# A change to a kernel

A Trainium2 kernel in raw Bass. Each change is traced through the code before it is run; then its result is given, and at the end why.

## The inputs

The reference program's inputs, by name, type and shape:

~~~text
r_dense: float32 [2048, 13]
r_sparse_idx: int32 [2048, 26]
L0_rec_emb_tables: float32 [26, 12500, 64]
L0_rec_dw1: float32 [13, 64]
L0_rec_db1: float32 [64]
L0_rec_dw2: float32 [64, 64]
L0_rec_db2: float32 [64]
L0_rec_ow1: float32 [2079, 512]
L0_rec_ob1: float32 [512]
L0_rec_ow2: float32 [512, 256]
L0_rec_ob2: float32 [256]
L0_rec_ow3: float32 [256, 128]
L0_rec_ob3: float32 [128]
L0_rec_ow4: float32 [128, 1]
L0_rec_ob4: float32 [1]
~~~

## The kernel

This version passes the check below.

~~~python
from contextlib import ExitStack
import numpy as np
import concourse.bass as bass
from concourse import mybir
F32 = mybir.dt.float32
I32 = mybir.dt.int32
U32 = mybir.dt.uint32
ALU = mybir.AluOpType
ACT = mybir.ActivationFunctionType
P = 128
GROUPS = [(0, 4), (4, 8), (8, 12), (12, 13)]
HALVES = [(0, 8), (8, 13)]
BATCHES = [(0, 4), (4, 8), (8, 12), (12, 15), (15, 16)]
def kernel_body(
    nc: bass.Bass,
    dense_t: bass.AP,
    idx: bass.AP,
    first: bass.AP,
    table: bass.AP,
    dw1: bass.AP,
    dw2: bass.AP,
    ow1: bass.AP,
    ow1_pairs: bass.AP,
    ow2: bass.AP,
    ow3: bass.AP,
    ow4: bass.AP,
    biases: bass.AP,
    ident: bass.AP,
    out: bass.AP,
    V: int,
):
    ND, B = dense_t.shape
    D = dw1.shape[1]
    H1, H2, H3 = ow1.shape[1], ow2.shape[1], ow3.shape[1]
    TILES = B // P
    NF = idx.shape[2]
    NP = NF // 2
    SLOTS = NF + 1
    NDELTA = (SLOTS - 1) // 2
    NPAIR = SLOTS * NDELTA
    QUAD = 32
    PC = 3
    PR = ow1_pairs.shape[0] // PC
    M1, M2 = H1 // P, H2 // P
    CHUNK = 512
    RING = 4
    NG = len(GROUPS)
    N = max(b - a for a, b in BATCHES) * P
    SETS = P // QUAD
    HALF = QUAD // 2
    GCOLS = SETS * SLOTS
    assert PR * PC >= NPAIR + 1 and PR <= P and 2 * D == P and H3 == P and H1 == CHUNK and GROUPS[-1][1] == NP
    assert TILES == BATCHES[-1][1] == 16
    with ExitStack() as ctx:
        def sb(name, shape, dt=F32):
            return ctx.enter_context(nc.sbuf_tensor(name, shape, dt))
        def psum(name, shape):
            return ctx.enter_context(nc.psum_tensor(name, shape, F32))
        def sem(name):
            return ctx.enter_context(nc.semaphore(name))
        tr_ps = psum("tr_ps", [P, 2, CHUNK])
        gram_ps = psum("gram_ps", [P, SETS, CHUNK])
        l1_ps = [psum(f"l1_ps{i}", [P, CHUNK]) for i in range(2)]
        first_sb = sb("first_sb", [P, 2, NF], I32)
        idx_raw = sb("idx_raw", [P, TILES, NF], I32)
        wrap = sb("wrap", [P, TILES, NF])
        idx_f = sb("idx_f", [P, TILES, NF])
        rows = sb("rows", [P, TILES, NF], U32)
        emb = sb("emb", [P, RING, NP, 2 * D])
        feat = [sb(f"feat{i}", [P, NP, P]) for i in range(2)]
        slots = [sb(f"slots{i}", [D, QUAD, SETS, QUAD]) for i in range(2)]
        gram_c = sb("gram_c", [P, QUAD, SLOTS])
        gram_b = [sb(f"gram_b{i}", [P, SLOTS + NDELTA, QUAD]) for i in range(2)]
        pairs_b = [sb(f"pairs_b{i}", [P, PC * PR]) for i in range(2)]
        pairs = [sb(f"pairs{i}", [PR, PC, P]) for i in range(2)]
        dense_sb = sb("dense_sb", [ND, B])
        dense_h = sb("dense_h", [D, B])
        dense_e = sb("dense_e", [D, B])
        dw1_sb = sb("dw1_sb", [ND, D])
        dw2_sb = sb("dw2_sb", [D, D])
        w1_sb = sb("w1_sb", [P, NP, H1])
        w1d_sb = sb("w1d_sb", [D, H1])
        w1p_sb = sb("w1p_sb", [PR, PC, H1])
        w2_sb = sb("w2_sb", [P, M1, H2])
        w3_sb = sb("w3_sb", [P, M2, H3])
        w4_sb = sb("w4_sb", [P, 1])
        bias_sb = sb("bias_sb", [P, 6])
        ident_sb = sb("ident_sb", [P, P])
        h1 = [sb(f"h1_{i}", [P, H1]) for i in range(2)]
        h1t = [sb(f"h1t{i}", [P, M1, N]) for i in range(2)]
        h2 = sb("h2", [P, M2, N])
        h3 = sb("h3", [P, N])
        y = sb("y", [1, B])
        OB2, OB3, DB1, DB2, OB4 = 0, M2, M2 + 1, M2 + 2, M2 + 3
        first_in = sem("first_in")
        idx_in = sem("idx_in")
        dense_w_in = sem("dense_w_in")
        ident_in = sem("ident_in")
        w1_in = [sem(f"w1_in{n}") for n in range(NG)]
        w1x_in = sem("w1x_in")
        w234_in = sem("w234_in")
        gathered = [[sem(f"gathered{r}_{n}") for n in range(NG)] for r in range(RING)]
        out_stored = sem("out_stored")
        idx_step = sem("idx_step")
        rows_in = sem("rows_in")
        consts_in = sem("consts_in")
        dense1_done = sem("dense1_done")
        dense2_done = sem("dense2_done")
        dense_h_ready = sem("dense_h_ready")
        dense_e_ready = sem("dense_e_ready")
        transposed = sem("transposed")
        feat_act = sem("feat_act")
        feat_dve = sem("feat_dve")
        dense_slot = sem("dense_slot")
        slots_act = sem("slots_act")
        slots_dve = sem("slots_dve")
        gram_done = sem("gram_done")
        gram_act = sem("gram_act")
        gram_dve = sem("gram_dve")
        gram_turned = sem("gram_turned")
        gram_ext = sem("gram_ext")
        pairs_picked = sem("pairs_picked")
        pairs_turned = sem("pairs_turned")
        pairs_in = sem("pairs_in")
        l1_done = sem("l1_done")
        h1_ready = sem("h1_ready")
        h1_turned = sem("h1_turned")
        h1t_ready = sem("h1t_ready")
        l2_done = sem("l2_done")
        l3_done = sem("l3_done")
        l4_done = sem("l4_done")
        upper_out = sem("upper_out")
        w1_dram = ow1[D:D + NP * P, :].rearrange("(k p) n -> p k n", p=P)
        block = ctx.enter_context(nc.Block())
        LOOP = TILES - 1
        def stage(t):
            b, s = divmod(t - 6, 4)
            return (b, s) if b >= 0 else (None, None)
        def upper_cols(b):
            return (BATCHES[b][1] - BATCHES[b][0]) * P
        def features_of(t):
            if t == 12:
                return [(11, 0, 14), (12, 0, 5)]
            if t == 13:
                return [(12, 5, 14), (13, 0, 10)]
            return [(t - 1, 0, 14)] if t >= 1 else []
        @block.sync
        def _(sp):
            sp.dma_start(first_sb[:], first).then_inc(first_in, 16)
            sp.dma_start(ident_sb[:], ident).then_inc(ident_in, 16)
            for n, (a, b) in enumerate(GROUPS):
                sp.dma_start(w1_sb[:, a:b, :], w1_dram[:, a:b, :]).then_inc(w1_in[n], 16)
            sp.dma_start(w1d_sb[:], ow1[0:D, :]).then_inc(w1x_in, 16)
            sp.dma_start(w1p_sb[:], ow1_pairs.rearrange("(c r) n -> r c n", r=PR)).then_inc(w1x_in, 16)
            sp.dma_start(w2_sb[:], ow2.rearrange("(k p) n -> p k n", p=P)).then_inc(w234_in, 16)
            sp.dma_start(w3_sb[:], ow3.rearrange("(k p) n -> p k n", p=P)).then_inc(w234_in, 16)
            sp.dma_start(w4_sb[:], ow4).then_inc(w234_in, 16)
            for b, (a, e) in enumerate(BATCHES):
                sp.wait_ge(upper_out, 4 * b + 4)
                sp.dma_start(out[a * P:e * P, :].rearrange("b o -> o b"), y[:, a * P:e * P]).then_inc(out_stored, 16)
            sp.wait_ge(out_stored, 16 * len(BATCHES))
        @block.gpsimd
        def _(pool):
            for t in range(TILES):
                pool.wait_ge(rows_in, min(t, 1) + 1)
                if t >= 3:
                    pool.wait_ge(transposed, (t - 3) * NG + 2)
                for n, (a, b) in enumerate(GROUPS):
                    for c in range(2 * a, 2 * b):
                        pool.indirect_dma_start(
                            out=emb[:, t % RING, c // 2, c % 2 * D:(c % 2 + 1) * D], out_offset=None, in_=table,
                            in_offset=bass.IndirectOffsetOnAxis(ap=rows[:, t, c:c + 1], axis=0),
                        ).then_inc(gathered[t % RING][n], 16)
        @block.vector
        def _(dve):
            step = 0
            for a, b in ((0, 1), (1, TILES)):
                if a == 0:
                    dve.wait_ge(first_in, 16)
                    r = first_sb[:, 1:2, :]
                else:
                    dve.wait_ge(idx_in, 16)
                    r = idx_raw[:, a:b, :]
                w, f = wrap[:, a:b, :], idx_f[:, a:b, :]
                base = first_sb[:, 0:1, :].to_broadcast([P, b - a, NF])
                nc.vector.tensor_scalar(w, r, 0.0, float(V), ALU.is_lt, ALU.mult).then_inc(idx_step, 1)
                dve.wait_ge(idx_step, step + 1)
                nc.vector.scalar_tensor_tensor(out=f, in0=r, scalar=float(-V), in1=w,
                                               op0=ALU.max, op1=ALU.add).then_inc(idx_step, 1)
                dve.wait_ge(idx_step, step + 2)
                nc.vector.scalar_tensor_tensor(out=rows[:, a:b, :], in0=f, scalar=float(V - 1), in1=base,
                                               op0=ALU.min, op1=ALU.add).then_inc(rows_in, 1)
                step += 2
            for i in range(2):
                nc.vector.memset(slots[i][:, :, :, SLOTS:QUAD], 0.0).then_inc(consts_in, 1)
                nc.vector.memset(pairs_b[i][:, NPAIR:NPAIR + 1], 1.0).then_inc(consts_in, 1)
                nc.vector.memset(pairs_b[i][:, NPAIR + 1:PC * PR], 0.0).then_inc(consts_in, 1)
            dve.wait_ge(dense_w_in, 4 * 16)
            def evac_features(t, n):
                a, b = GROUPS[n]
                src = tr_ps[:, n % 2, 0:(b - a) * P].rearrange("p (k c) -> p k c", c=P)
                dve.wait_ge(transposed, t * NG + n + 1)
                nc.vector.tensor_copy(feat[t % 2][:, a:b, :], src).then_inc(feat_dve, 1)
            def odd_slots(t, h):
                a, b = HALVES[h]
                src = feat[t % 2][D:P, a:b, :].rearrange("p k (c i) -> p i c k", i=QUAD)
                dve.wait_ge(feat_act, 2 * t + h + 1)
                dve.wait_ge(feat_dve, 2 * t + h + 1)
                nc.vector.tensor_copy(slots[t % 2][:, :, :, NP + a:NP + b], src).then_inc(slots_dve, 1)
            def pairs_copy(t):
                dve.wait_ge(pairs_turned, t + 1)
                nc.vector.tensor_copy(pairs[t % 2][:], tr_ps[0:PR, 0, 0:PC * P].rearrange(
                    "p (c b) -> p c b", b=P)).then_inc(pairs_in, 1)
            def hidden1_turn(t):
                dve.wait_ge(h1_turned, t + 1)
                b = sum(t >= e for _, e in BATCHES)
                c = (t - BATCHES[b][0]) * P
                nc.vector.tensor_copy(h1t[b % 2][:, :, c:c + P],
                                      l1_ps[t % 2][:].rearrange("p (m b) -> p m b", b=P)).then_inc(h1t_ready, 1)
            def gram_copies(t, half):
                dve.wait_ge(gram_done, 2 * t + half + 1)
                for q in (2, 3):
                    src = gram_ps[q * QUAD:(q + 1) * QUAD, :, q * SLOTS:q * SLOTS + (SETS - 1) * GCOLS + SLOTS]
                    src = bass.AP(tensor=src.tensor, offset=src.offset,
                                  ap=[src.ap[0], [CHUNK, SETS], [GCOLS, SETS], [1, SLOTS]])
                    last = nc.vector.tensor_copy(
                        gram_c[q * QUAD:(q + 1) * QUAD, half * HALF:(half + 1) * HALF, :].rearrange(
                            "p (k r) g -> p k r g", r=SETS), src)
                last.then_inc(gram_dve, 1)
            def turn_gram(t):
                dve.wait_ge(gram_act, 2 * t + 2)
                dve.wait_ge(gram_dve, 2 * t + 2)
                if t >= 2:
                    dve.wait_ge(pairs_picked, t - 1)
                nc.vector.transpose(gram_b[t % 2][:, 0:SLOTS, :],
                                    gram_c[:].rearrange("p i g -> p g i")).then_inc(gram_turned, 1)
            def hidden2(b):
                n = upper_cols(b)
                dve.wait_ge(l2_done, 2 * b + 2)
                nc.vector.tensor_scalar(h2[:, 1, 0:n], tr_ps[:, 1, 0:n], bias_sb[:, OB2 + 1:OB2 + 2], 0.0,
                                        ALU.add, ALU.max).then_inc(upper_out, 1)
            for t in range(LOOP):
                if stage(t - 1)[1] == 1:
                    hidden2(stage(t - 1)[0])
                if t >= 2:
                    gram_copies(t - 2, 1)
                evac_features(t, 1)
                if t >= 2:
                    turn_gram(t - 2)
                if 3 <= t <= 12:
                    hidden1_turn(t - 3)
                evac_features(t, 3)
                if t >= 2:
                    pairs_copy(t - 2)
                if t >= 1:
                    gram_copies(t - 1, 0)
                odd_slots(t, 0)
                odd_slots(t, 1)
                if t in (12, 13):
                    hidden1_turn(t - 2)
            gram_copies(13, 1)
            turn_gram(13)
            hidden1_turn(12)
            gram_copies(14, 0)
            gram_copies(14, 1)
            turn_gram(14)
            evac_features(15, 1)
            pairs_copy(13)
            pairs_copy(14)
            hidden1_turn(13)
            evac_features(15, 3)
            odd_slots(15, 0)
            odd_slots(15, 1)
            hidden1_turn(14)
            hidden2(2)
            gram_copies(15, 0)
            gram_copies(15, 1)
            turn_gram(15)
            hidden2(3)
            pairs_copy(15)
            hidden1_turn(15)
            hidden2(4)
        @block.scalar
        def _(act):
            act.dma_start(idx_raw[:], idx).then_inc(idx_in, 16)
            act.dma_start(bias_sb[:], biases).then_inc(dense_w_in, 16)
            act.dma_start(dense_sb[:], dense_t).then_inc(dense_w_in, 16)
            act.dma_start(dw1_sb[:], dw1).then_inc(dense_w_in, 16)
            act.dma_start(dw2_sb[:], dw2).then_inc(dense_w_in, 16)
            act.wait_ge(dense_w_in, 4 * 16)
            for c in range(B // CHUNK):
                cols = slice(c * CHUNK, (c + 1) * CHUNK)
                act.wait_ge(dense1_done, c + 1)
                nc.scalar.activation(dense_h[:, cols], gram_ps[0:D, c, :], ACT.Relu,
                                     bias=bias_sb[0:D, DB1:DB1 + 1]).then_inc(dense_h_ready, 1)
            for c in range(B // CHUNK):
                cols = slice(c * CHUNK, (c + 1) * CHUNK)
                act.wait_ge(dense2_done, c + 1)
                nc.scalar.activation(dense_e[:, cols], gram_ps[0:D, c, :], ACT.Relu,
                                     bias=bias_sb[0:D, DB2:DB2 + 1]).then_inc(dense_e_ready, 1)
            act.wait_ge(dense_e_ready, B // CHUNK)
            def evac_features(t, n):
                a, b = GROUPS[n]
                src = tr_ps[:, n % 2, 0:(b - a) * P].rearrange("p (k c) -> p k c", c=P)
                act.wait_ge(transposed, t * NG + n + 1)
                nc.scalar.copy(feat[t % 2][:, a:b, :], src).then_inc(feat_act, 1)
            def even_slots(t, h):
                a, b = HALVES[h]
                src = feat[t % 2][0:D, a:b, :].rearrange("p k (c i) -> p i c k", i=QUAD)
                act.wait_ge(feat_act, 2 * t + h + 1)
                act.wait_ge(feat_dve, 2 * t + h + 1)
                nc.scalar.copy(slots[t % 2][:, :, :, a:b], src).then_inc(slots_act, 1)
            def gram_copies(t, half):
                act.wait_ge(gram_done, 2 * t + half + 1)
                for q in (0, 1):
                    src = gram_ps[q * QUAD:(q + 1) * QUAD, :, q * SLOTS:q * SLOTS + (SETS - 1) * GCOLS + SLOTS]
                    src = bass.AP(tensor=src.tensor, offset=src.offset,
                                  ap=[src.ap[0], [CHUNK, SETS], [GCOLS, SETS], [1, SLOTS]])
                    last = nc.scalar.copy(
                        gram_c[q * QUAD:(q + 1) * QUAD, half * HALF:(half + 1) * HALF, :].rearrange(
                            "p (k r) g -> p k r g", r=SETS), src)
                last.then_inc(gram_act, 1)
            def pick_pairs(t):
                act.wait_ge(gram_turned, t + 1)
                g = gram_b[t % 2]
                nc.scalar.copy(g[:, SLOTS:SLOTS + NDELTA, SLOTS - NDELTA:SLOTS],
                               g[:, 0:NDELTA, SLOTS - NDELTA:SLOTS]).then_inc(gram_ext, 1)
                act.wait_ge(gram_ext, t + 1)
                flat = g[:].rearrange("p g f -> p (g f)")
                src = bass.AP(tensor=flat.tensor, offset=flat.offset + QUAD,
                              ap=[flat.ap[0], [QUAD + 1, SLOTS], [QUAD, NDELTA]])
                nc.scalar.copy(pairs_b[t % 2][:, 0:NPAIR].rearrange("p (s d) -> p s d", d=NDELTA), src).then_inc(
                    pairs_picked, 1)
            def hidden1(t):
                act.wait_ge(l1_done, t + 1)
                nc.scalar.activation(h1[t % 2][:], l1_ps[t % 2][:], ACT.Relu).then_inc(h1_ready, 1)
            def hidden2(b):
                n = upper_cols(b)
                act.wait_ge(l2_done, 2 * b + 1)
                nc.scalar.activation(h2[:, 0, 0:n], tr_ps[:, 1, 0:n], ACT.Relu,
                                     bias=bias_sb[:, OB2:OB2 + 1]).then_inc(upper_out, 1)
            def hidden3(b):
                n = upper_cols(b)
                act.wait_ge(l3_done, b + 1)
                nc.scalar.activation(h3[:, 0:n], tr_ps[:, 1, 0:n], ACT.Relu,
                                     bias=bias_sb[:, OB3:OB3 + 1]).then_inc(upper_out, 1)
            def result(b):
                n, c = upper_cols(b), BATCHES[b][0] * P
                act.wait_ge(l4_done, b + 1)
                nc.scalar.activation(y[0:1, c:c + n], tr_ps[0:1, 1, 0:n], ACT.Identity,
                                     bias=bias_sb[0:1, OB4:OB4 + 1]).then_inc(upper_out, 1)
            def dense_slots(t):
                nc.scalar.copy(slots[t % 2][:, :, :, NF], dense_e[:, t * P:(t + 1) * P].rearrange(
                    "p (c i) -> p i c", i=QUAD)).then_inc(dense_slot, 1)
            for t in range(LOOP):
                b, s = stage(t - 1)
                if s == 0:
                    hidden2(b)
                elif s == 2:
                    hidden3(b)
                elif s == 3:
                    result(b)
                if t >= 2:
                    gram_copies(t - 2, 1)
                evac_features(t, 0)
                evac_features(t, 2)
                if t >= 2:
                    pick_pairs(t - 2)
                if t >= 1:
                    gram_copies(t - 1, 0)
                dense_slots(t)
                even_slots(t, 0)
                even_slots(t, 1)
                if t >= 2:
                    hidden1(t - 2)
            gram_copies(13, 1)
            pick_pairs(13)
            gram_copies(14, 0)
            gram_copies(14, 1)
            pick_pairs(14)
            hidden2(2)
            evac_features(15, 0)
            hidden1(13)
            hidden1(14)
            evac_features(15, 2)
            dense_slots(15)
            even_slots(15, 0)
            even_slots(15, 1)
            gram_copies(15, 0)
            hidden3(2)
            result(2)
            gram_copies(15, 1)
            hidden2(3)
            pick_pairs(15)
            hidden1(15)
            hidden3(3)
            result(3)
            hidden2(4)
            hidden3(4)
            result(4)
        @block.tensor
        def _(pe):
            pe.wait_ge(dense_w_in, 4 * 16)
            for c in range(B // CHUNK):
                nc.tensor.matmul(gram_ps[0:D, c, :], dw1_sb[:], dense_sb[:, c * CHUNK:(c + 1) * CHUNK],
                                 start=True, stop=True).then_inc(dense1_done, 1)
            for c in range(B // CHUNK):
                pe.wait_ge(dense_h_ready, c + 1)
                nc.tensor.matmul(gram_ps[0:D, c, :], dw2_sb[:], dense_h[:, c * CHUNK:(c + 1) * CHUNK],
                                 start=True, stop=True).then_inc(dense2_done, 1)
            pe.wait_ge(ident_in, 16)
            pe.wait_ge(consts_in, 6)
            pe.wait_ge(dense_e_ready, B // CHUNK)
            def transposes(t, n):
                a, b = GROUPS[n]
                if 2 * t + n // 2 > 0:
                    pe.wait_ge((feat_act, feat_dve)[n % 2], 2 * t + n // 2)
                if n == 0 and t >= 3:
                    pe.wait_ge(pairs_in, min(t - 2, 13))
                if n == 1 and stage(t - 1)[0] is not None:
                    pe.wait_ge(upper_out, 4 * stage(t - 1)[0] + stage(t - 1)[1] + 1)
                pe.wait_ge(gathered[t % RING][n], (t // RING + 1) * 32 * (b - a))
                for k in range(a, b):
                    last = nc.tensor.transpose(tr_ps[:, n % 2, (k - a) * P:(k - a + 1) * P], emb[:, t % RING, k, :],
                                               ident_sb[:])
                last.then_inc(transposed, 1)
            def turn_pairs(t, evacuated):
                pe.wait_ge(feat_act, evacuated)
                if t >= 1:
                    pe.wait_ge(pairs_in, t)
                pe.wait_ge(pairs_picked, t + 1)
                for c in range(PC):
                    mm = nc.tensor.transpose(tr_ps[0:PR, 0, c * P:(c + 1) * P],
                                             pairs_b[t % 2][:, c * PR:(c + 1) * PR], ident_sb[:])
                mm.then_inc(pairs_turned, 1)
            def gram(t, half):
                if half == 0:
                    pe.wait_ge(dense_slot, t + 1)
                    pe.wait_ge(slots_act, 2 * t + 2)
                    pe.wait_ge(slots_dve, 2 * t + 2)
                if 2 * t + half > 0:
                    pe.wait_ge(gram_act, 2 * t + half)
                    pe.wait_ge(gram_dve, 2 * t + half)
                for i in range(half * HALF, (half + 1) * HALF):
                    k, r = i % HALF // SETS, i % SETS
                    mm = nc.tensor.matmul(gram_ps[:, k, r * GCOLS:(r + 1) * GCOLS], slots[t % 2][:, i].rearrange("p c f -> p (c f)"),
                                          slots[t % 2][:, i, :, 0:SLOTS],
                                          start=True, stop=True)
                mm.then_inc(gram_done, 1)
            def features1(t, a, b):
                for n in range(a, b):
                    if n == 0:
                        if t == 0:
                            pe.wait_ge(w1x_in, 32)
                            for w in w1_in:
                                pe.wait_ge(w, 16)
                        if t >= 2:
                            pe.wait_ge(h1t_ready, t - 1)
                        nc.tensor.matmul(l1_ps[t % 2][:], dense_e[:, t * P:(t + 1) * P], w1d_sb[:],
                                         start=True, stop=False)
                    else:
                        if n in (1, 9):
                            pe.wait_ge(feat_act, 2 * t + 1 + n // 9)
                            pe.wait_ge(feat_dve, 2 * t + 1 + n // 9)
                        nc.tensor.matmul(l1_ps[t % 2][:], feat[t % 2][:, n - 1, :], w1_sb[:, n - 1, :],
                                         start=False, stop=False)
            def pairs1(t):
                pe.wait_ge(pairs_in, t + 1)
                for c in range(PC):
                    mm = nc.tensor.matmul(l1_ps[t % 2][:], pairs[t % 2][:, c, :], w1p_sb[:, c, :],
                                          start=False, stop=c == PC - 1)
                mm.then_inc(l1_done, 1)
            def turn_hidden1(t):
                pe.wait_ge(h1_ready, t + 1)
                for m in range(M1):
                    mm = nc.tensor.transpose(l1_ps[t % 2][:, m * P:(m + 1) * P], h1[t % 2][:, m * P:(m + 1) * P],
                                             ident_sb[:])
                mm.then_inc(h1_turned, 1)
            def upper(b, s, newest):
                n = upper_cols(b)
                pe.wait_ge(feat_dve, 2 * newest + 2)
                if b + s > 0:
                    pe.wait_ge(upper_out, 4 * b + s)
                if s == 0:
                    pe.wait_ge(h1t_ready, BATCHES[b][1])
                    if b == 0:
                        pe.wait_ge(w234_in, 48)
                if s in (0, 1):
                    for k in range(M1):
                        mm = nc.tensor.matmul(tr_ps[:, 1, 0:n], w2_sb[:, k, s * P:(s + 1) * P], h1t[b % 2][:, k, 0:n],
                                              start=(k == 0), stop=(k == M1 - 1))
                    mm.then_inc(l2_done, 1)
                elif s == 2:
                    for k in range(M2):
                        mm = nc.tensor.matmul(tr_ps[:, 1, 0:n], w3_sb[:, k, :], h2[:, k, 0:n],
                                              start=(k == 0), stop=(k == M2 - 1))
                    mm.then_inc(l3_done, 1)
                else:
                    nc.tensor.matmul(tr_ps[0:1, 1, 0:n], w4_sb[:], h3[:, 0:n], start=True, stop=True).then_inc(l4_done, 1)
            for t in range(LOOP - 1):
                transposes(t, 0)
                transposes(t, 1)
                if 3 <= t <= 12:
                    turn_hidden1(t - 3)
                transposes(t, 2)
                transposes(t, 3)
                if t >= 1:
                    gram(t - 1, 0)
                if t >= 2:
                    turn_pairs(t - 2, 2 * t + 2)
                    pairs1(t - 2)
                for n, (u, a, b) in enumerate(features_of(t)):
                    if n == 0:
                        features1(u, a, a + 5)
                        gram(t - 1, 1)
                        features1(u, a + 5, b)
                    else:
                        turn_hidden1(t - 2)
                        features1(u, a, b)
                if stage(t)[0] is not None:
                    upper(*stage(t), t)
            transposes(14, 0)
            transposes(14, 1)
            transposes(14, 2)
            transposes(14, 3)
            gram(13, 0)
            turn_pairs(12, 30)
            pairs1(12)
            features1(13, 10, 14)
            gram(13, 1)
            turn_hidden1(12)
            features1(14, 0, 7)
            gram(14, 0)
            features1(14, 7, 14)
            gram(14, 1)
            upper(2, 0, 14)
            transposes(15, 0)
            transposes(15, 1)
            turn_pairs(13, 31)
            pairs1(13)
            turn_pairs(14, 31)
            pairs1(14)
            turn_hidden1(13)
            features1(15, 0, 9)
            pe.wait_ge(pairs_in, 15)
            transposes(15, 2)
            transposes(15, 3)
            features1(15, 9, 14)
            turn_hidden1(14)
            upper(2, 1, 15)
            gram(15, 0)
            upper(2, 2, 15)
            upper(2, 3, 15)
            gram(15, 1)
            upper(3, 0, 15)
            upper(3, 1, 15)
            turn_pairs(15, 32)
            pairs1(15)
            upper(3, 2, 15)
            turn_hidden1(15)
            upper(3, 3, 15)
            for s in range(4):
                upper(4, s, 15)
def pair_rows(slots, deltas, emb_of_slot):
    n = len(emb_of_slot)
    number = {}
    for f in range(n):
        for g in range(f + 1, n):
            number[f, g] = len(number)
    order = []
    for s in range(slots):
        for d in range(1, deltas + 1):
            f, g = emb_of_slot[s], emb_of_slot[(s + d) % slots]
            order.append(number[min(f, g), max(f, g)])
    return order
def kernel(**inputs):
    import numpy as _np
    import concourse.bacc as _bacc
    from concourse import mybir as _mybir
    from concourse.bass_utils import run_bass_kernel_spmd as _run
    x = {k.removeprefix("L0_rec_"): _np.asarray(v) for k, v in inputs.items()}
    NF, V, D = x["emb_tables"].shape
    B = x["r_dense"].shape[0]
    NP, SLOTS = NF // 2, NF + 1
    tiles = B // P
    idx = x["r_sparse_idx"].reshape(tiles, P, NF).transpose(1, 0, 2)
    emb_of_slot = [2 * k + 1 for k in range(NP)] + [2 * k + 2 for k in range(NP)] + [0]
    ow1_pairs = _np.zeros((3 * 118, x["ow1"].shape[1]), _np.float32)
    ow1_pairs[0:351] = x["ow1"][SLOTS * D:][_np.array(pair_rows(SLOTS, NF // 2, emb_of_slot))]
    ow1_pairs[351] = x["ob1"]
    biases = _np.zeros((P, 6), _np.float32)
    biases[:, 0:2] = x["ob2"].reshape(2, P).T
    biases[:, 2] = x["ob3"]
    biases[0:D, 3] = x["db1"]
    biases[0:D, 4] = x["db2"]
    biases[0, 5] = x["ob4"][0]
    base = _np.tile(_np.arange(NF, dtype=_np.int32) * V, (P, 1))
    arrays = {
        "dense_t_dram": x["r_dense"].T,
        "idx_dram": idx,
        "first_dram": _np.stack([base, idx[:, 0]], axis=1),
        "table_dram": x["emb_tables"].reshape(NF * V, D),
        "dw1_dram": x["dw1"],
        "dw2_dram": x["dw2"],
        "ow1_dram": x["ow1"],
        "ow1_pairs_dram": ow1_pairs,
        "ow2_dram": x["ow2"],
        "ow3_dram": x["ow3"],
        "ow4_dram": x["ow4"],
        "biases_dram": biases,
        "ident_dram": _np.eye(P, dtype=_np.float32),
    }
    arrays = {k: _np.ascontiguousarray(v) for k, v in arrays.items()}
    nc = _bacc.Bacc("TRN2", target_bir_lowering=False, num_devices=1)
    args = [nc.dram_tensor(k, a.shape, _mybir.dt.from_np(a.dtype), kind="ExternalInput").ap()
            for k, a in arrays.items()]
    args.append(nc.dram_tensor("out_dram", (B, 1), F32, kind="ExternalOutput").ap())
    kernel_body(nc, *args, V)
    r = _run(nc, [arrays], core_ids=[0])
    return r.results[0]["out_dram"]
~~~

## The check

Each version is built for the chip and then run in the instruction-level simulator with its race detector on. The run must end, and the outputs must be finite and agree with the reference within bounds. A version can fail by a data race, a semaphore race, a deadlock, NaN or inf, wrong values, a read of memory that it has not written, or a refusal by the build. The simulator fills memory that was never written with NaN and refuses most reads of bytes that still belong to an earlier tile. The race detector takes semaphore waits and drains, with what follows from them, as order. Queue order serves between TensorE's matmuls and transposes, except in the row-tile case below; on another engine it does not order a compute instruction's write after an earlier compute instruction's read, whatever the distance. It also counts as data races, when nothing orders them, two engines on one PSUM bank and 32-partition quadrant, reads included; two matmuls from different row tiles of one tiling mode into one bank and quadrant; and two Pool instructions in which different Q7 cores both read or both write the same 16 partitions, the cores being counted from each operand's start partition. A wait on an engine's compute instruction covers its earlier compute instructions. Most reads of SBUF or PSUM bytes last written under another tensor's name are refused, padding included.

## Change 1, to the kernel above

~~~diff
--- before.py
+++ after.py
@@ -9,7 +9,6 @@
 ACT = mybir.ActivationFunctionType
 P = 128
 GROUPS = [(0, 4), (4, 8), (8, 12), (12, 13)]
-HALVES = [(0, 8), (8, 13)]
 BATCHES = [(0, 4), (4, 8), (8, 12), (12, 15), (15, 16)]
 def kernel_body(
     nc: bass.Bass,
@@ -68,7 +67,7 @@
         rows = sb("rows", [P, TILES, NF], U32)
         emb = sb("emb", [P, RING, NP, 2 * D])
         feat = [sb(f"feat{i}", [P, NP, P]) for i in range(2)]
-        slots = [sb(f"slots{i}", [D, QUAD, SETS, QUAD]) for i in range(2)]
+        slots = [sb(f"slots{i}", [P, HALF, SETS, QUAD]) for i in range(2)]
         gram_c = sb("gram_c", [P, QUAD, SLOTS])
         gram_b = [sb(f"gram_b{i}", [P, SLOTS + NDELTA, QUAD]) for i in range(2)]
         pairs_b = [sb(f"pairs_b{i}", [P, PC * PR]) for i in range(2)]
@@ -138,12 +137,10 @@
             return (b, s) if b >= 0 else (None, None)
         def upper_cols(b):
             return (BATCHES[b][1] - BATCHES[b][0]) * P
+        LEAD = {8: 3, 9: 6, 10: 9, 11: 12, 12: 14}
         def features_of(t):
-            if t == 12:
-                return [(11, 0, 14), (12, 0, 5)]
-            if t == 13:
-                return [(12, 5, 14), (13, 0, 10)]
-            return [(t - 1, 0, 14)] if t >= 1 else []
+            behind = (t - 1, LEAD.get(t - 1, 0), 14)
+            return [behind, (t, 0, LEAD[t])] if t in LEAD else [behind]
         @block.sync
         def _(sp):
             sp.dma_start(first_sb[:], first).then_inc(first_in, 16)
@@ -201,12 +198,13 @@
                 src = tr_ps[:, n % 2, 0:(b - a) * P].rearrange("p (k c) -> p k c", c=P)
                 dve.wait_ge(transposed, t * NG + n + 1)
                 nc.vector.tensor_copy(feat[t % 2][:, a:b, :], src).then_inc(feat_dve, 1)
-            def odd_slots(t, h):
-                a, b = HALVES[h]
-                src = feat[t % 2][D:P, a:b, :].rearrange("p k (c i) -> p i c k", i=QUAD)
-                dve.wait_ge(feat_act, 2 * t + h + 1)
-                dve.wait_ge(feat_dve, 2 * t + h + 1)
-                nc.vector.tensor_copy(slots[t % 2][:, :, :, NP + a:NP + b], src).then_inc(slots_dve, 1)
+            def odd_slots(t):
+                dve.wait_ge(feat_act, 2 * t + 2)
+                dve.wait_ge(feat_dve, 2 * t + 2)
+                for h in range(2):
+                    src = feat[t % 2][D:P].rearrange("p k (c h j) -> p h j c k", h=2, j=HALF)[:, h]
+                    last = nc.vector.tensor_copy(slots[t % 2][h * D:(h + 1) * D, :, :, NP:2 * NP], src)
+                last.then_inc(slots_dve, 1)
             def pairs_copy(t):
                 dve.wait_ge(pairs_turned, t + 1)
                 nc.vector.tensor_copy(pairs[t % 2][:], tr_ps[0:PR, 0, 0:PC * P].rearrange(
@@ -219,13 +217,14 @@
                                       l1_ps[t % 2][:].rearrange("p (m b) -> p m b", b=P)).then_inc(h1t_ready, 1)
             def gram_copies(t, half):
                 dve.wait_ge(gram_done, 2 * t + half + 1)
+                if half == 0 and t >= 1:
+                    dve.wait_ge(gram_turned, t)
                 for q in (2, 3):
-                    src = gram_ps[q * QUAD:(q + 1) * QUAD, :, q * SLOTS:q * SLOTS + (SETS - 1) * GCOLS + SLOTS]
-                    src = bass.AP(tensor=src.tensor, offset=src.offset,
-                                  ap=[src.ap[0], [CHUNK, SETS], [GCOLS, SETS], [1, SLOTS]])
-                    last = nc.vector.tensor_copy(
-                        gram_c[q * QUAD:(q + 1) * QUAD, half * HALF:(half + 1) * HALF, :].rearrange(
-                            "p (k r) g -> p k r g", r=SETS), src)
+                    rows_q = slice(q * QUAD, (q + 1) * QUAD)
+                    src = gram_ps[rows_q, :, 0:SETS * GCOLS].rearrange(
+                        "p (h k) (r c g) -> p h k r c g", h=2, r=SETS, c=SETS)[:, :, :, :, q, :]
+                    dst = gram_c[rows_q].rearrange("p (h w k r) g -> p h w k r g", h=2, w=2, k=2)[:, :, half]
+                    last = nc.vector.tensor_copy(dst, src)
                 last.then_inc(gram_dve, 1)
             def turn_gram(t):
                 dve.wait_ge(gram_act, 2 * t + 2)
@@ -239,7 +238,7 @@
                 dve.wait_ge(l2_done, 2 * b + 2)
                 nc.vector.tensor_scalar(h2[:, 1, 0:n], tr_ps[:, 1, 0:n], bias_sb[:, OB2 + 1:OB2 + 2], 0.0,
                                         ALU.add, ALU.max).then_inc(upper_out, 1)
-            for t in range(LOOP):
+            for t in range(LOOP - 1):
                 if stage(t - 1)[1] == 1:
                     hidden2(stage(t - 1)[0])
                 if t >= 2:
@@ -247,36 +246,41 @@
                 evac_features(t, 1)
                 if t >= 2:
                     turn_gram(t - 2)
-                if 3 <= t <= 12:
+                if 3 <= t <= 8:
                     hidden1_turn(t - 3)
                 evac_features(t, 3)
                 if t >= 2:
                     pairs_copy(t - 2)
                 if t >= 1:
                     gram_copies(t - 1, 0)
-                odd_slots(t, 0)
-                odd_slots(t, 1)
-                if t in (12, 13):
+                odd_slots(t)
+                if t >= 8:
                     hidden1_turn(t - 2)
+            gram_copies(12, 1)
+            turn_gram(12)
+            gram_copies(13, 0)
             gram_copies(13, 1)
+            evac_features(14, 1)
             turn_gram(13)
+            evac_features(14, 3)
+            pairs_copy(12)
+            odd_slots(14)
             hidden1_turn(12)
+            pairs_copy(13)
             gram_copies(14, 0)
+            hidden2(2)
             gram_copies(14, 1)
             turn_gram(14)
             evac_features(15, 1)
-            pairs_copy(13)
             pairs_copy(14)
             hidden1_turn(13)
             evac_features(15, 3)
-            odd_slots(15, 0)
-            odd_slots(15, 1)
+            odd_slots(15)
             hidden1_turn(14)
-            hidden2(2)
             gram_copies(15, 0)
+            hidden2(3)
             gram_copies(15, 1)
             turn_gram(15)
-            hidden2(3)
             pairs_copy(15)
             hidden1_turn(15)
             hidden2(4)
@@ -304,21 +308,23 @@
                 src = tr_ps[:, n % 2, 0:(b - a) * P].rearrange("p (k c) -> p k c", c=P)
                 act.wait_ge(transposed, t * NG + n + 1)
                 nc.scalar.copy(feat[t % 2][:, a:b, :], src).then_inc(feat_act, 1)
-            def even_slots(t, h):
-                a, b = HALVES[h]
-                src = feat[t % 2][0:D, a:b, :].rearrange("p k (c i) -> p i c k", i=QUAD)
-                act.wait_ge(feat_act, 2 * t + h + 1)
-                act.wait_ge(feat_dve, 2 * t + h + 1)
-                nc.scalar.copy(slots[t % 2][:, :, :, a:b], src).then_inc(slots_act, 1)
+            def even_slots(t):
+                act.wait_ge(feat_act, 2 * t + 2)
+                act.wait_ge(feat_dve, 2 * t + 2)
+                for h in range(2):
+                    src = feat[t % 2][0:D].rearrange("p k (c h j) -> p h j c k", h=2, j=HALF)[:, h]
+                    last = nc.scalar.copy(slots[t % 2][h * D:(h + 1) * D, :, :, 0:NP], src)
+                last.then_inc(slots_act, 1)
             def gram_copies(t, half):
                 act.wait_ge(gram_done, 2 * t + half + 1)
+                if half == 0 and t >= 1:
+                    act.wait_ge(gram_turned, t)
                 for q in (0, 1):
-                    src = gram_ps[q * QUAD:(q + 1) * QUAD, :, q * SLOTS:q * SLOTS + (SETS - 1) * GCOLS + SLOTS]
-                    src = bass.AP(tensor=src.tensor, offset=src.offset,
-                                  ap=[src.ap[0], [CHUNK, SETS], [GCOLS, SETS], [1, SLOTS]])
-                    last = nc.scalar.copy(
-                        gram_c[q * QUAD:(q + 1) * QUAD, half * HALF:(half + 1) * HALF, :].rearrange(
-                            "p (k r) g -> p k r g", r=SETS), src)
+                    rows_q = slice(q * QUAD, (q + 1) * QUAD)
+                    src = gram_ps[rows_q, :, 0:SETS * GCOLS].rearrange(
+                        "p (h k) (r c g) -> p h k r c g", h=2, r=SETS, c=SETS)[:, :, :, :, q, :]
+                    dst = gram_c[rows_q].rearrange("p (h w k r) g -> p h w k r g", h=2, w=2, k=2)[:, :, half]
+                    last = nc.scalar.copy(dst, src)
                 last.then_inc(gram_act, 1)
             def pick_pairs(t):
                 act.wait_ge(gram_turned, t + 1)
@@ -350,9 +356,11 @@
                 nc.scalar.activation(y[0:1, c:c + n], tr_ps[0:1, 1, 0:n], ACT.Identity,
                                      bias=bias_sb[0:1, OB4:OB4 + 1]).then_inc(upper_out, 1)
             def dense_slots(t):
-                nc.scalar.copy(slots[t % 2][:, :, :, NF], dense_e[:, t * P:(t + 1) * P].rearrange(
-                    "p (c i) -> p i c", i=QUAD)).then_inc(dense_slot, 1)
-            for t in range(LOOP):
+                src = dense_e[:, t * P:(t + 1) * P].rearrange("p (c h j) -> p h j c", h=2, j=HALF)
+                for h in range(2):
+                    last = nc.scalar.copy(slots[t % 2][h * D:(h + 1) * D, :, :, NF], src[:, h])
+                last.then_inc(dense_slot, 1)
+            for t in range(LOOP - 1):
                 b, s = stage(t - 1)
                 if s == 0:
                     hidden2(b)
@@ -369,32 +377,39 @@
                 if t >= 1:
                     gram_copies(t - 1, 0)
                 dense_slots(t)
-                even_slots(t, 0)
-                even_slots(t, 1)
+                even_slots(t)
                 if t >= 2:
                     hidden1(t - 2)
+            gram_copies(12, 1)
+            pick_pairs(12)
+            gram_copies(13, 0)
             gram_copies(13, 1)
+            result(1)
+            evac_features(14, 0)
+            evac_features(14, 2)
+            dense_slots(14)
+            even_slots(14)
+            hidden1(12)
             pick_pairs(13)
+            hidden1(13)
             gram_copies(14, 0)
+            hidden2(2)
             gram_copies(14, 1)
+            hidden3(2)
             pick_pairs(14)
-            hidden2(2)
             evac_features(15, 0)
-            hidden1(13)
+            result(2)
             hidden1(14)
             evac_features(15, 2)
             dense_slots(15)
-            even_slots(15, 0)
-            even_slots(15, 1)
+            even_slots(15)
+            hidden2(3)
             gram_copies(15, 0)
-            hidden3(2)
-            result(2)
             gram_copies(15, 1)
-            hidden2(3)
             pick_pairs(15)
-            hidden1(15)
             hidden3(3)
             result(3)
+            hidden1(15)
             hidden2(4)
             hidden3(4)
             result(4)
@@ -436,16 +451,18 @@
             def gram(t, half):
                 if half == 0:
                     pe.wait_ge(dense_slot, t + 1)
-                    pe.wait_ge(slots_act, 2 * t + 2)
-                    pe.wait_ge(slots_dve, 2 * t + 2)
+                    pe.wait_ge(slots_act, t + 1)
+                    pe.wait_ge(slots_dve, t + 1)
                 if 2 * t + half > 0:
                     pe.wait_ge(gram_act, 2 * t + half)
                     pe.wait_ge(gram_dve, 2 * t + half)
-                for i in range(half * HALF, (half + 1) * HALF):
-                    k, r = i % HALF // SETS, i % SETS
-                    mm = nc.tensor.matmul(gram_ps[:, k, r * GCOLS:(r + 1) * GCOLS], slots[t % 2][:, i].rearrange("p c f -> p (c f)"),
-                                          slots[t % 2][:, i, :, 0:SLOTS],
-                                          start=True, stop=True)
+                for j in range(half * HALF // 2, (half + 1) * HALF // 2):
+                    for h in range(2):
+                        x = slots[t % 2][h * D:(h + 1) * D, j]
+                        bank, r = 2 * h + j // SETS % 2, j % SETS
+                        mm = nc.tensor.matmul(gram_ps[:, bank, r * GCOLS:(r + 1) * GCOLS],
+                                              x.rearrange("p c f -> p (c f)"), x[:, :, 0:SLOTS],
+                                              start=True, stop=True)
                 mm.then_inc(gram_done, 1)
             def features1(t, a, b):
                 for n in range(a, b):
@@ -500,7 +517,7 @@
             for t in range(LOOP - 1):
                 transposes(t, 0)
                 transposes(t, 1)
-                if 3 <= t <= 12:
+                if 3 <= t <= 8:
                     turn_hidden1(t - 3)
                 transposes(t, 2)
                 transposes(t, 3)
@@ -509,35 +526,42 @@
                 if t >= 2:
                     turn_pairs(t - 2, 2 * t + 2)
                     pairs1(t - 2)
-                for n, (u, a, b) in enumerate(features_of(t)):
-                    if n == 0:
-                        features1(u, a, a + 5)
-                        gram(t - 1, 1)
-                        features1(u, a + 5, b)
-                    else:
-                        turn_hidden1(t - 2)
-                        features1(u, a, b)
+                if 1 <= t <= 12:
+                    u, a, b = features_of(t)[0]
+                    features1(u, a, min(a + 5, b))
+                    gram(t - 1, 1)
+                    features1(u, min(a + 5, b), b)
+                if t >= 8:
+                    if t == 13:
+                        gram(12, 1)
+                    turn_hidden1(t - 2)
+                for u, a, b in features_of(t)[1:]:
+                    features1(u, a, b)
                 if stage(t)[0] is not None:
                     upper(*stage(t), t)
+            features1(13, 0, 14)
+            gram(13, 0)
+            gram(13, 1)
             transposes(14, 0)
             transposes(14, 1)
             transposes(14, 2)
             transposes(14, 3)
-            gram(13, 0)
             turn_pairs(12, 30)
             pairs1(12)
-            features1(13, 10, 14)
-            gram(13, 1)
             turn_hidden1(12)
-            features1(14, 0, 7)
+            features1(14, 0, 8)
+            turn_pairs(13, 30)
+            pairs1(13)
+            features1(14, 8, 14)
             gram(14, 0)
-            features1(14, 7, 14)
+            upper(2, 0, 14)
+            upper(2, 1, 14)
             gram(14, 1)
-            upper(2, 0, 14)
+            upper(2, 2, 14)
             transposes(15, 0)
+            upper(2, 3, 14)
+            pe.wait_ge(upper_out, 12)
             transposes(15, 1)
-            turn_pairs(13, 31)
-            pairs1(13)
             turn_pairs(14, 31)
             pairs1(14)
             turn_hidden1(13)
@@ -545,20 +569,17 @@
             pe.wait_ge(pairs_in, 15)
             transposes(15, 2)
             transposes(15, 3)
+            turn_hidden1(14)
             features1(15, 9, 14)
-            turn_hidden1(14)
-            upper(2, 1, 15)
+            upper(3, 0, 15)
             gram(15, 0)
-            upper(2, 2, 15)
-            upper(2, 3, 15)
+            upper(3, 1, 15)
             gram(15, 1)
-            upper(3, 0, 15)
-            upper(3, 1, 15)
+            upper(3, 2, 15)
+            upper(3, 3, 15)
             turn_pairs(15, 32)
             pairs1(15)
-            upper(3, 2, 15)
             turn_hidden1(15)
-            upper(3, 3, 15)
             for s in range(4):
                 upper(4, s, 15)
 def pair_rows(slots, deltas, emb_of_slot):
~~~

### Trace

1. Hunks in order.
- `HALVES` removed.
- `slots` becomes [128,16,4,32]; two halves of 64 partitions.
- `features_of` uses `LEAD`; `l1_ps`, `feat`.
- DVE `odd_slots`: two copies, one `slots_dve` increment.
- DVE `gram_copies`: new `gram_turned` wait, new views of `gram_ps`, `gram_c`.
- DVE loop to t=13, new tail.
- ACT `even_slots`, `gram_copies`, `dense_slots`: the same changes; loop to t=13, new tail.
- PE `gram`: slot waits `t + 1`; operands at partition 0 or 64; bank `2*h + j//4%2`.
- PE loop and tail reordered: `tr_ps`, `l1_ps`, `upper_out`, `pairs_in`.

2. Constants: D=64, NP=13, NF=26, SLOTS=27, GCOLS=108, HALF=16, SETS=4. `slots` shrinks from 16 KiB to 8 KiB a partition.

3. Row tiles in `gram`. Half 0 runs j=0..7: h=0 (row tile 0) writes banks 0,1; h=1 (row tile 64) writes banks 2,3. Half 1 (j=8..15) gives j//4%2 = 0,1 again. No bank sees both row tiles. Columns end at 432, inside 512. Both operands come from `x`, so they share a start partition.

4. Layout. Column index of a tile is c*32+h*16+j. In `gram_c`, i = h*16+w*8+k*4+r with w=half, and j = half*8+k*4+r, which matches bank (h k). The diagonal block c=q is chosen for quadrant q. ACT reads quadrants 0,1 and DVE 2,3, so no bank-quadrant is shared. Values agree.

5. Operand shape. The `gram_copies` source has free dims h,k,r,g with steps 1024,512,108,1; the destination 432,108,27,1. That is four free dims, and the Trainium skill (SBUF — State Buffer) gives an operand a 4-D layout, so the count fits. The memset of columns 27:32 now covers all 128 partitions; columns 0:27 are written for both h.

6. Slot counts. One increment per tile on `dense_slot`, `slots_act`, `slots_dve`, on the last copy, and a wait covers the earlier copy; `t + 1` fits. Can `slots[t%2]` be rewritten while gram(t-2) reads? In the loop `gram_copies(t - 2, 1)` waits `gram_done` first; in the tails `gram_copies(12, 1)` precedes slots(14) and `gram_copies(13, 1)` precedes slots(15). Closed by those waits.

7. PE loop, t=0: features_of(0)[1:] is empty. t=8: turn_hidden1(5), features(7,0..14), turn_hidden1(6), features(8,0..3), which waits `h1t_ready >= 7`; DVE gives hidden1_turn(5) and then (6) in its t=8 trip. ACT hidden1(6) needs only pairs1(6). No cycle. t=12: features(11,12..14), (12,0..14). t=13: gram(12,0), pairs1(11), gram(12,1), turn_hidden1(11), upper(1,3). `h1_turned` increments stay in tile order.

8. PE tail against deadlock.
- features1(13) waits `h1t_ready >= 12`, given at the end of DVE t=13.
- gram(13,0) needs `gram_act`/`gram_dve` >= 26: `gram_copies(12, 1)` opens both tails. gram(13,1) needs 27; those copies wait `gram_turned >= 13` from turn_gram(12).
- transposes(14,0) waits `pairs_in >= 12`; (14,1) waits `upper_out >= 8` from result(1), which follows ACT `gram_copies(13, 1)`, already met.
- features1(14) waits `h1t_ready >= 13`: DVE hidden1_turn(12) follows odd_slots(14), reachable; ACT hidden1(12) follows even_slots(14).
- turn_pairs(13,30) waits `pairs_in >= 13`, `pairs_picked >= 14`; both come earlier in their queues' reach.
- gram(14,0), upper(2,0): ACT gram_copies(14,0), hidden2(2) gives 9; upper(2,1) then DVE hidden2(2) gives 10; upper(2,2), hidden3(2) gives 11.
- transposes(15,0), upper(2,3), ACT evac(15,0) then result(2) gives 12; transposes(15,1).
- turn_pairs(14,31), hidden1(14), turn_hidden1(13), transposes(15,2), (15,3) (needs `feat_dve >= 31`), upper(3,0) needs `h1t_ready >= 15`, given after odd_slots(15).
- upper(3,0) → 13, gram(15,0), upper(3,1) → DVE hidden2(3) 14 after its gram_copies(15,0); gram(15,1); hidden3(3) follows pick_pairs(15), which needs turn_gram(15), reachable; the rest follows.
No cycle appears. `upper_out` increments are chained one by one through PE's waits.

9. `tr_ps` bank 0. Does transposes(15,0) overwrite the bank while DVE pairs_copy(13) reads it? Its own wait is `min(t - 2, 13)` = 13, covering only pairs_copy(12). But pairs1(13) earlier on PE waited `pairs_in >= 14`. Closed. turn_pairs(14,31) waits evac(15,0); transposes(15,2) has `pe.wait_ge(pairs_in, 15)`. turn_pairs(15,32) waits evac(15,2). transposes(14,0) after pairs_copy(11): 12 covers it.

10. `tr_ps` bank 1. transposes(15,1) follows `upper_out >= 12`. transposes(15,3) waits `feat_dve >= 31`; upper(3,0) waits 32. upper(2,0) waits `feat_dve >= 30` and `upper_out >= 8`. All ordered.

11. `feat` rewrites. evac(t) into feat[t%2] follows transposes(t), after features1(t-2) in PE order: features(11) ends at t=12, features(12) at t=12, features1(13) before transposes(14), features1(14) before transposes(15). Do ACT's even_slots(t-2) and DVE's odd_slots(t-2) reads precede cross-engine writes? gram(12,0) waited both slot counts before transposes(14); gram(13,0) before transposes(15). In the loop gram(t-2,0) precedes transposes(t). Closed. Lead features with n in (1,9) wait `feat_*`; chunks that start past 9 inherit earlier waits.

12. `gram_c` and `gram_b`. Half 0 copies of t wait `gram_turned >= t` on both engines; half 1 follows that wait. turn_gram(t) waits `pairs_picked >= t-1`, covering pick_pairs(t-2). `gram_ps` rewrites wait both copy counts.

13. `pairs_b[t%2]`: pick_pairs(14) against turn_pairs(12): ACT hidden1(12) waited `l1_done`, later on PE. pick_pairs(15) against turn_pairs(13): hidden1(13). pick_pairs(13) follows hidden1(11). `pairs[t%2]`: pairs_copy(t) waits turn_pairs(t), after pairs1(t-2).

14. `h1[t%2]`: hidden1(13) waits pairs1(13), after turn_hidden1(11); hidden1(14) after turn_hidden1(12); hidden1(15) after (13). `l1_ps`: features1(15) waits `h1t_ready >= 14`. Transposes into `l1_ps` wait `h1_ready`.

15. `h1t[b%2]`. Tile 8 (b=2) is written at DVE t=10 after turn_hidden1(8); upper(0,0),(0,1) ran at t=6,7. Tile 12 (b=3) overwrites h1t[1] after upper(1,1) at t=11. Tile 15 overwrites h1t[0] after upper(2,1). upper(1,0) at t=10 needs `h1t_ready >= 8`, met at t=9. `h2` rewrites wait l2_done, after upper(b-1,2) on PE; `h3` likewise.

16. `emb` ring. Gather t overwrites slot t%4 of tile t-4 after `transposed >= (t-3)*4+2`; the transposes keep tile order, so this covers tile t-4.

17. Weighing. No race, cycle or index fault was found. The remaining doubts are the builder's acceptance of the four-free-dim copies and of partition-shifting ACT copies (64 partitions, source 0, destination 64), where the Trainium skill does not say more than step 5 used. The riskiest access is transposes(15,0) into `tr_ps` bank 0, whose own wait stops at 13; `pe.wait_ge(pairs_in, t + 1)` in pairs1(13) closes it. The row-tile matmuls are kept apart by `bank = 2 * h + ...`. The version is expected to pass.

Verdict before the run: it passes the check (chance of passing: 77 in 100).

### Result

The version passed the check. It also gave the right result on a Trainium2 chip.

## Why change 1 passed

A near version failed with a data race:

~~~text
RaceCondition: Single-core race (core 0)
WRITE(gram_c) without proper synchronization with prior op READ(gram_c) which is DVE instruction #159, but this WRITE is only synchronized with DVE instructions through #158.
Prior Instruction I-1665 : DVE StreamTranspose wait:S[pairs_picked]>=11 out=[dt.float32@gram_b0_set:[[1280, 128], [1, 864]]] in=[dt.float32@gram_c_set:[[864, 128], [1, 27], [27, 32]]]  update:S[gram_turned]++1
Current Instruction I-1667 : DVE TensorCopy wait:S[gram_done]>=27 out=[dt.float32@gram_c_set+55296:[[864, 32], [432, 2], [1, 216]]] in=[dt.float32@gram_ps_set+131126:[[2048, 32], [512, 4], [108, 4], [1, 27]]] 
~~~

From that version to this one:

~~~diff
--- before.py
+++ after.py
@@ -218,4 +218,6 @@
             def gram_copies(t, half):
                 dve.wait_ge(gram_done, 2 * t + half + 1)
+                if half == 0 and t >= 1:
+                    dve.wait_ge(gram_turned, t)
                 for q in (2, 3):
                     rows_q = slice(q * QUAD, (q + 1) * QUAD)
@@ -316,4 +318,6 @@
             def gram_copies(t, half):
                 act.wait_ge(gram_done, 2 * t + half + 1)
+                if half == 0 and t >= 1:
+                    act.wait_ge(gram_turned, t)
                 for q in (0, 1):
                     rows_q = slice(q * QUAD, (q + 1) * QUAD)
@@ -392,9 +396,9 @@
             hidden2(2)
             gram_copies(14, 1)
+            hidden3(2)
             pick_pairs(14)
             evac_features(15, 0)
+            result(2)
             hidden1(14)
-            hidden3(2)
-            result(2)
             evac_features(15, 2)
             dense_slots(15)
~~~

The reordered tails bring a write of `gram_c` directly behind the transpose that reads it. The DVE tail opens with `gram_copies(12, 1)`, `turn_gram(12)`, `gram_copies(13, 0)`. The near version's message names that pair: I-1665 waits `pairs_picked>=11`, so t-1=11 and it is `turn_gram(12)`. I-1667 waits `gram_done>=27` = 2·13+0+1, so it is `gram_copies(13, 0)`, at offset 55296 = 64·864, quadrant q=2.

The rule comes from the check: off TensorE, queue order does not order a compute instruction's write after an earlier compute instruction's read. `gram_done >= 27` did not cover the transpose: `gram(13, 0)` waits `gram_dve >= 26`, given just before it, in line with the message's #158 against #159.

In the original kernel, and still in the loop, the cover comes through ACT and PE: after `turn_gram(t - 2)`, `pairs_copy(t - 2)` waits `pairs_turned`, which follows `pairs_picked` and so `gram_turned`, before DVE's `gram_copies(t - 1, 0)`. In the original tail ACT ran `pick_pairs(13)` before `gram_copies(14, 0)`. DVE's copy was covered through PE: `gram(14, 0)` followed `features1(14, 0, 7)`, whose wait `h1t_ready >= 13` is met by `hidden1_turn(12)`, which DVE ran after `turn_gram(13)`.

The passing version closes it with `dve.wait_ge(gram_turned, t)` for half 0: at t=13 this is the increment of `turn_gram(12)`. The matching ACT wait adds no order: each ACT `gram_copies(t, 0)` with t >= 1 already follows `pick_pairs(t - 1)`, which waits `gram_turned >= t`. A version with the DVE wait alone was not run. The third hunk of the diff moves `hidden3(2)` and `result(2)` ahead of `hidden1(14)` in ACT's tail, well after the pair that the message names, and does not bear on this race. Whether the unguarded order harms a chip was not run either.

The trace in hindsight. Step 12 decided the race that the message reports: "Half 0 copies of t wait `gram_turned >= t` on both engines" is the line that closes it. Step 17 ranked another access as riskiest, the `tr_ps` bank 0 write, rightly closed by pairs1(13).



The build and the chip run settle the doubts of steps 5 and 17: the reshaped `gram_copies` operands and the ACT copies from partition 0 to partition 64 were accepted and gave right values. The message prints the DVE copy with three free dims on the source and two on the destination, so the builder merged the dims that step 5 counted as four. No step rested on left-out lines.

To carry over. When a tail is reordered so that a write of a single-buffered tile such as `gram_c` lands right after its last reader on the same non-TensorE engine, check that a semaphore wait on the increment of that reader or of a later compute instruction of its engine, direct or through another engine, or an explicit drain, stands before the write.
